# A change to a kernel

A Trainium2 kernel in raw Bass. Each change is traced through the code before it is run; then its result is given, and at the end why.

## The inputs

From the reference program:

~~~python
kernel_name = 'mk_audio_tower_d4_tok_audfeat1024_r4_0fc6c4'
~~~

The reference program's inputs, by name, type and shape:

~~~text
x: float32 [32, 375, 80]
L0_tok_W1: float32 [640, 256]
L0_tok_b1: float32 [256]
L0_tok_W2: float32 [256, 256]
L0_tok_b2: float32 [256]
L0_tok_gamma: float32 [256]
L0_tok_beta: float32 [256]
L0_attn_ln_g: float32 [256]
L0_attn_ln_b: float32 [256]
L0_attn_w_qkv: float32 [768, 256]
L0_attn_b_qkv: float32 [768]
L0_attn_w_ent: float32 [1, 256]
L0_attn_b_ent: float32 [1]
L0_attn_w_out: float32 [256, 256]
L0_attn_b_out: float32 [256]
L0_ffn_weight_int8: int8 [256, 256]
L0_ffn_weight_scale: float32 [256, 1]
L0_ffn_bias: float32 [256]
L1_attn_Wqkv: float32 [256, 768]
L1_attn_bqkv: float32 [768]
L1_attn_Wproj: float32 [256, 256]
L1_attn_bproj: float32 [256]
L1_ffn_w_freq_real: float32 [256, 256]
L1_ffn_w_freq_imag: float32 [256, 256]
L1_ffn_bias: float32 [256]
L2_attn_w_attn: float32 [256, 768]
L2_attn_w_proj: float32 [256, 256]
L2_attn_lambda_q1: float32 [8]
L2_attn_lambda_q2: float32 [8]
L2_attn_lambda_k1: float32 [8]
L2_attn_lambda_k2: float32 [8]
L2_attn_gamma: float32 [16]
L2_ffn_Wr: float32 [256, 8]
L2_ffn_W1: float32 [8, 256, 1024]
L2_ffn_W2: float32 [8, 1024, 256]
L3_attn_W_in: float32 [256, 1024]
L3_attn_conv_w: float32 [512, 4]
L3_attn_conv_b: float32 [512]
L3_attn_W_x: float32 [512, 48]
L3_attn_W_dt: float32 [16, 512]
L3_attn_b_dt: float32 [512]
L3_attn_A_log: float32 [512, 16]
L3_attn_D: float32 [512]
L3_attn_W_out: float32 [512, 256]
L3_attn_gamma: float32 [256]
L3_attn_beta: float32 [256]
L3_ffn_gw1: float32 [64, 256]
L3_ffn_gb1: float32 [64]
L3_ffn_gw2: float32 [8, 64]
L3_ffn_gb2: float32 [8]
L3_ffn_qWm: float32 [256, 256]
L3_ffn_qU: float32 [8, 256, 16]
L3_ffn_qS: float32 [8, 16]
L3_ffn_qV: float32 [8, 16, 256]
L3_ffn_qb: float32 [256]
L3_ffn_kWm: float32 [256, 256]
L3_ffn_kU: float32 [8, 256, 16]
L3_ffn_kS: float32 [8, 16]
L3_ffn_kV: float32 [8, 16, 256]
L3_ffn_kb: float32 [256]
L3_ffn_vWm: float32 [256, 256]
L3_ffn_vU: float32 [8, 256, 16]
L3_ffn_vS: float32 [8, 16]
L3_ffn_vV: float32 [8, 16, 256]
L3_ffn_vb: float32 [256]
L3_ffn_oWm: float32 [256, 256]
L3_ffn_oU: float32 [8, 256, 16]
L3_ffn_oS: float32 [8, 16]
L3_ffn_oV: float32 [8, 16, 256]
L3_ffn_ob: float32 [256]
~~~

## The kernel

This version passes the check below. Parts that the changes do not touch are left out, as marked.

~~~python
import math
from contextlib import ExitStack
import numpy as np
import concourse.bass as bass
from concourse import mybir
F32 = mybir.dt.float32
BF16 = mybir.dt.bfloat16
I8 = mybir.dt.int8
I32 = mybir.dt.int32
U32 = mybir.dt.uint32
ACT = mybir.ActivationFunctionType
ALU = mybir.AluOpType
AX = mybir.AxisListType
P = 128
B = 32
FRAMES, BANDS = 375, 80
STRIDE, WINDOW = 4, 8
T = 93
D = 256
DC = D // P
GU = 4
G = B // GU
# ... lines 23 to 26 left out
class Chain:
    def __init__(self, eng, sem, base=0):
        self.eng, self.sem, self.base = eng, sem, base
    def link(self, ins):
        self.base = self.base + 1
        ins.then_inc(self.sem, 1)
        self.eng.wait_ge(self.sem, self.base)
class Scope:
    def __init__(self, nc, name):
        self.nc, self.name, self.stack, self.semaphores = nc, name, ExitStack(), []
# ... lines 37 to 43 left out
    def sb(self, name, shape, dt=F32):
        return self.stack.enter_context(self.nc.sbuf_tensor(f"{self.name}_{name}", shape, dt))
    def ps(self, name, shape, dt=F32):
        return self.stack.enter_context(self.nc.psum_tensor(f"{self.name}_{name}", shape, dt))
    def sem(self, name):
        self.semaphores.append(self.nc.alloc_semaphore(f"{self.name}_{name}"))
        return self.semaphores[-1]
def constants(nc, top, shared):
    shared["ident"] = ident = top.sb("ident", [P, P])
# ... lines 53 to 60 stand in the diff
            @block.gpsimd
            def _(pool):
                pool.memset(ident[:, :], 0.0).then_inc(filled, 1)
                pool.memset(minus_half[:, :], -0.5).then_inc(filled, 1)
                pool.memset(blank[:, :], 0.0).then_inc(filled, 1)
                pool.wait_ge(filled, 3)
                pool.affine_select(out=ident[:, :], in_=ident[:, :], compare_op=ALU.not_equal, fill=1.0, base=0,
                                   pattern=[[-1, P]], channel_multiplier=1).then_inc(filled, 1)
# ... lines 69 to 73 left out
def tokenizer(nc, shared, dram):
    hidden, ident, minus_half = shared["hidden"], shared["ident"], shared["minus_half"]
    BLOCK = STRIDE * BANDS
    NBLK = T + 1
    rows = [P, P, BLOCK - 2 * P]
    with Scope(nc, "tok") as s:
# ... lines 80 to 86 left out
        stat = s.sb("stat", [P, DC, G, 6])
# ... lines 88 to 106 left out
        with nc.Block() as block:
# ... lines 108 to 174 left out
            def _(dve):
                with dve.Fori(0, G) as g:
                    for c in range(DC):
                        dve.wait_ge(second_relu, 2 * g + c + 1)
                        dve.bn_stats(stat[:, c, g, :], hid2[:, c, bass.ds(g * GT, GT)]).then_inc(step, 1)
                dve.wait_ge(step, 2 * G)
                steps = Chain(dve, step, 2 * G)
                for c in range(DC):
                    steps.link(dve.bn_aggr(agg[:, c, :], stat[:, c, :, :]))
# ... lines 184 to 188 left out
                dve.tensor_tensor(fold[:, 3, :], cols[:, 3, :], fold[:, 0, :], ALU.subtract).then_inc(folded, 1)
                with dve.Fori(0, G) as g:
                    for u in range(GU):
                        dve.wait_ge(turned, 4 * g + u + 1)
                        dve.tensor_copy(hidden[0:T, 4 * g + u, :], pst[0:T, u % 2, 0:D]).then_inc(placed, 1)
                        measure_dve(dve, shared, 4 * g + u, placed, 4 * g + u + 1)
            @block.gpsimd
            def _(pool):
# ... lines 197 to 209 stand in the diff
        self.spread = s.sem(prefix + "spread")
        self.rooted = s.sem(prefix + "rooted")
        self.normed = s.sem(prefix + "normed")
        self.turned = s.sem(prefix + "turned")
        self.xT_ready = s.sem(prefix + "xT_ready")
def norm_statistics_dve(dve, n, source, eps, first_only=False):
    if not n.known:
        with dve.Fori(0, G) as g:
            for u in range(GU):
                dve.bn_stats(n.stat[0:T, GU * g + u, :], source[0:T, GU * g + u, :]).then_inc(n.measured, 1)
        dve.wait_ge(n.measured, B)
    mean_e, m2_e, mean_o, m2_o = (n.stat[0:T, :, k] for k in (1, 2, 4, 5))
# ... lines 222 to 224 left out
    dve.tensor_tensor(t[1], mean_e, mean_o, ALU.subtract).then_inc(n.step, 1)
    dve.tensor_tensor(t[2], m2_e, m2_o, ALU.add).then_inc(n.step, 1)
    steps.base = 3
    dve.wait_ge(n.step, 3)
    dve.tensor_scalar(n.mean[0:T, :], t[0], 0.5, None, ALU.mult).then_inc(n.step, 1)
# ... lines 230 to 234 left out
def measure_dve(dve, shared, b, added, count):
    dve.wait_ge(added, count)
    dve.bn_stats(shared["stat"][0:T, b, :], shared["hidden"][0:T, b, :])
def norm_root_pool(pool, n, minus_half):
    pool.wait_ge(n.spread, 1)
    for part in (slice(0, GU), slice(GU, B)):
        pool.tensor_tensor(n.rstd[0:T, part], n.tmp[0:T, 0, part], minus_half[0:T, part], ALU.pow).then_inc(n.rooted, 1)
def norm_group_dve(dve, n, g, source, rounds=0):
# ... lines 243 to 247 left out
    for u in range(GU):
        b = GU * g + u
        dve.tensor_scalar(n.xn[0:T, u, :], source[0:T, b, :], n.mean[0:T, bass.ds(b, 1)], n.rstd[0:T, bass.ds(b, 1)],
                          ALU.subtract, ALU.mult).then_inc(n.normed, 1)
# ... lines 252 to 261 left out
def norm_group_act(act, n, g, banks, scale=None, shift=None):
    act.wait_ge(n.turned, GU * g + GU)
    for c in range(DC):
        act.activation(n.xT[:, c, :], banks[:, c, 0:GT], ACT.Identity,
                       bias=0.0 if shift is None else shift[:, c:c + 1],
                       scale=1.0 if scale is None else scale[:, c:c + 1]).then_inc(n.xT_ready, 1)
class Attention:
    def __init__(self, s, maps, causal, exp_scale):
# ... lines 270 to 279 left out
        self.only = s.sb("only", [P, self.variants])
# ... lines 281 to 283 left out
        self.split = s.sb("split", [P, self.split_width], BF16)
# ... lines 285 to 298 left out
        self.const_ready = s.sem("att_const")
# ... lines 300 to 338 left out
def attention_constants_pool(pool, a):
# ... lines 340 to 342 left out
    pool.memset(a.split[:, :], 0.0).then_inc(a.const_ready, 1)
    pool.wait_ge(a.const_ready, 4)
    for part in range(2):
        pool.affine_select(out=a.sel[:, :, :], in_=a.sel[:, :, :], compare_op=ALU.not_equal, fill=1.0,
                           base=-part * a.maps, pattern=[[-1, a.maps], [0, T]],
                           channel_multiplier=1).then_inc(a.const_ready, 1)
        pool.wait_ge(a.const_ready, 5 + part)
    if a.causal:
# ... lines 351 to 363 left out
        if a.merged:
            pool.affine_select(out=a.sel[:, :, :], in_=a.sel[:, :, :], compare_op=ALU.not_equal, fill=1.0,
                               base=-2 * a.maps, pattern=[[0, a.maps], [-1, T]],
                               channel_multiplier=1).then_inc(a.const_ready, 1)
def attention_constants_dve(dve, a, ident):
    rows = ident[:, :].rearrange("p (h v e) -> p v h e", h=2, v=a.variants)
# ... lines 370 to 377 left out
def attention_pool(pool, a, root=None):
# ... lines 379 to 381 left out
    def cut(b, buf, c):
# ... lines 383 to 386 left out
        pool.tensor_copy(a.k[:, buf, c, :], a.k_all[:, c, bass.ds(b * T, T)]).then_inc(a.cut_ready, 1)
# ... lines 388 to 405 left out
def attention_pe(pe, a, ident, ident16, w_out, before_out=None, extra_out=None):
# ... lines 407 to 483 left out
    def utterance(b, buf, first, last, second=False):
# ... lines 485 to 500 left out
    pe.wait_ge(a.v_ready if a.v_gated is None else a.v_gated, B)
# ... lines 502 to 531 left out
def attention_dve(dve, a, steps, contexts, add, finish=None, shared=None):
# ... lines 533 to 537 left out
    def split(b):
        dve.wait_ge(a.maxed, 2 + (b + 1) * a.units)
        dve.tensor_copy(a.split[0:T, 0:a.maps], a.negmax[0:T, :]).then_inc(a.half_split, 1)
        dve.wait_ge(a.half_split, b + 1)
        dve.tensor_tensor(a.split[0:T, a.maps:2 * a.maps], a.negmax[0:T, :], a.split[0:T, 0:a.maps],
                          ALU.subtract).then_inc(a.split_ready, 1)
        dve.wait_ge(a.split_ready, b + 1)
# ... lines 545 to 583 left out
class GroupSteps:
    def __init__(self, eng, sem, base, per):
        self.eng, self.sem, self.base, self.per = eng, sem, base, per
# ... lines 587 to 589 left out
    def link(self, ins):
        self.n += 1
        ins.then_inc(self.sem, 1)
        self.eng.wait_ge(self.sem, self.g * self.per + (self.base + self.n))
    def end(self):
        assert self.n == self.per, (self.n, self.per)
def load_rows(eng, tile, vector, sem, rows=T):
# ... lines 597 to 619 left out
def queries_keys_act(act, a, g, q_bias, k_bias):
    for kept, bank, done, ready, bias in ((a.q_all, a.ps_s, a.q_done, a.q_ready, q_bias),
                                          (a.k_all, a.ps_t, a.k_done, a.k_ready, k_bias)):
        for m in range(DC):
            act.wait_ge(done, DC * g + m + 1)
            act.activation(kept[:, m, bass.ds(g * GT, GT)], bank[:, m, 0:GT], ACT.Identity,
                           bias=0.0 if bias is None else bias[:, m:m + 1]).then_inc(ready, 1)
def gated_attention(nc, shared, dram):
    hidden, ident, ident16, minus_half = (shared[k] for k in ("hidden", "ident", "ident16", "minus_half"))
    TEMPERATURE, OUT_SCALE, EPS, EPS2 = 0.1, 0.1, 1e-5, 1e-6
    with Scope(nc, "gattn") as s:
# ... lines 631 to 641 left out
        summed = s.sb("summed", [P, D])
# ... lines 643 to 646 left out
        with nc.Block() as block:
# ... lines 648 to 691 left out
            def _(dve):
# ... lines 693 to 741 left out
                def add(b):
                    dve.wait_ge(a.out_done, b + 1)
                    dve.tensor_tensor(summed[0:T, :], a.ps_g[0:T, 0, 0:D], o_bias[0:T, :], ALU.add).then_inc(a.biased, 1)
# ... lines 745 to 749 left out
def quantised_linear(nc, shared, dram):
    hidden, ident, ident16, minus_half = (shared[k] for k in ("hidden", "ident", "ident16", "minus_half"))
    TE = T + 1
    with Scope(nc, "quant") as s:
# ... lines 754 to 771 left out
        with nc.Block() as block:
# ... lines 773 to 779 left out
            def _(pool):
# ... lines 781 to 783 left out
                pool.partition_all_reduce(most[:, 1:2], most[:, 0:1], P, bass.bass_isa.ReduceOp.max).then_inc(most_ready, 1)
# ... lines 785 to 813 left out
            def _(dve):
                norm_statistics_dve(dve, n, hidden, 1e-5)
                with dve.Fori(0, G) as g:
                    for u in range(GU):
                        b = GU * g + u
                        dve.tensor_scalar(x1[0:T, b, :], hidden[0:T, b, :], n.mean[0:T, bass.ds(b, 1)],
                                          n.rstd[0:T, bass.ds(b, 1)], ALU.subtract, ALU.mult).then_inc(x1_ready, 1)
# ... lines 821 to 836 left out
                def quantise(g):
# ... lines 838 to 844 left out
                    dve.tensor_scalar(xq[0:T, :, :], x, ROUND, None, ALU.subtract).then_inc(rounded, 1)
                def group(g, last):
# ... lines 847 to 853 left out
                    dve.tensor_tensor(y, y, bias[0:T, :].unsqueeze(1).broadcast_to(wide), ALU.add).then_inc(added, 1)
# ... lines 855 to 861 left out
def frequency_linear(nc, shared, dram):
    hidden, ident, minus_half = (shared[k] for k in ("hidden", "ident", "minus_half"))
    with Scope(nc, "freq") as s:
# ... lines 865 to 867 left out
        back = s.sb("back", [P, 2, DC, D])
# ... lines 869 to 872 left out
        summed = s.sb("summed", [P, 2, D])
        ps_t = s.ps("turned", [P, 2, 512])
        ps_y = s.ps("product", [P, 2, 512])
        w_loaded, prepared, fold_done, fold_ready, y_done, step, added = (
            s.sem(k) for k in ("w_loaded", "prepared", "fold_done", "fold_ready", "y_done", "step", "added"))
        with nc.Block() as block:
# ... lines 879 to 889 left out
            def _(act):
                act.wait_ge(w_loaded, 80)
                act.activation(minus_sin[:, :, :], dft[:, 1, :, :], ACT.Copy, scale=-1.0).then_inc(prepared, 1)
                act.activation(back[:, 0, :, :], dft[:, 0, :, :], ACT.Copy, scale=1.0 / D).then_inc(prepared, 1)
                act.activation(back[:, 1, :, :], dft[:, 1, :, :], ACT.Copy, scale=-1.0 / D).then_inc(prepared, 1)
# ... lines 895 to 900 left out
                with act.Fori(0, G) as g:
                    act.wait_ge(y_done, GU * g)
                    norm_group_act(act, n, g, ps_t)
            @block.tensor
            def _(pe):
# ... lines 906 to 925 left out
                def group(g, last):
                    pe.wait_ge(n.xT_ready, 2 * g + 2)
                    for u in range(GU):
# ... lines 929 to 937 left out
                        mm.then_inc(y_done, 1)
                over_groups(pe, group)
            @block.vector
            def _(dve):
# ... lines 942 to 945 left out
                def group(g, last):
# ... lines 947 to 949 left out
                    for u in range(GU):
                        dve.wait_ge(y_done, GU * g + u + 1)
# ... lines 952 to 962 left out
def layer1_attention(nc, shared, dram):
    hidden, ident, ident16, minus_half = (shared[k] for k in ("hidden", "ident", "ident16", "minus_half"))
    TP = 96
    qkv = nc.dram_tensor("qkv_rows", (B, 3, TP, D), F32, kind="Internal").ap()
    with Scope(nc, "rattn") as s:
# ... lines 968 to 971 left out
        rows = s.sb("rows", [P, 2, 3, D])
# ... lines 973 to 975 left out
        summed = s.sb("summed", [P, D])
        in_loaded, out_loaded, rows_clear, y_done, y_copied = (
            s.sem(k) for k in ("in_loaded", "out_loaded", "rows_clear", "y_done", "y_copied"))
# ... lines 979 to 982 left out
        with nc.Block() as block:
            @block.sync
            def _(sync):
# ... lines 986 to 1001 left out
                def group(g, j, last):
                    for u in range(GU):
                        sync.wait_ge(y_copied, 2 * GU * g + (2 * u + 2))
# ... lines 1005 to 1016 left out
            def _(act):
                def turned(kept, done, ready, g):
                    for m in range(DC):
                        act.wait_ge(done, DC * g + (m + 1))
                        act.activation(kept[:, m, bass.ds(g * GT, GT)], a.ps_t[:, m, 0:GT], ACT.Copy).then_inc(ready, 1)
                def group(g, j, last):
                    if g >= 2:
                        turned(a.q_all, a.q_done, a.q_ready, g - 2)
                    if not last:
                        act.wait_ge(y_done, GU * (g + 1))
# ... lines 1027 to 1036 left out
            def _(pe):
# ... lines 1038 to 1050 left out
                def group(g, j, last):
                    pe.wait_ge(n.xT_ready, 2 * g + 2)
                    for u in range(GU):
                        if u == GU - 1 and not last:
                            norm_group_pe(pe, n, g + 1, a.ps_s, ident)
                        if GU * g + u >= 2:
                            pe.wait_ge(y_copied, 2 * (GU * g + u - 1))
# ... lines 1058 to 1061 left out
                        mm.then_inc(y_done, 1)
# ... lines 1063 to 1073 left out
                pe.wait_ge(y_copied, 2 * B)
# ... lines 1075 to 1077 left out
            def _(dve):
# ... lines 1079 to 1089 left out
                def group(g, j, last):
                    if not last:
                        norm_group_dve(dve, n, g + 1, hidden)
                    for u in range(GU):
                        dve.wait_ge(y_done, GU * g + u + 1)
                        if GU * g + u >= 2:
                            dve.wait_ge(stored[u % 2], 32 * g + 16 * (u // 2))
                        dve.tensor_tensor(rows[0:T, u % 2, 0:2, :].rearrange("p a d -> p (a d)"), product(u, 0, 2 * D),
                                          bias[0:T, 0:2 * D], ALU.add).then_inc(y_copied, 1)
                        dve.tensor_tensor(rows[0:T, u % 2, 2, :], product(u, 1, D), bias[0:T, 2 * D:],
                                          ALU.add).then_inc(y_copied, 1)
# ... lines 1101 to 1108 left out
                def context(b, buf):
                    outputs = a.ps_o[0:T, buf, 0:HEADS * (HD + 1)].rearrange("p (h e) -> p h e", h=HEADS)
                    steps.link(dve.reciprocal(a.rden[0:T, 0, :], outputs[:, :, HD]))
                    steps.link(dve.tensor_tensor(a.ctx[0:T, buf, :].rearrange("p (h e) -> p h e", h=HEADS),
                                                 outputs[:, :, 0:HD],
                                                 a.rden[0:T, 0, :].unsqueeze(2).broadcast_to([T, HEADS, HD]), ALU.mult))
# ... lines 1115 to 1117 left out
                def add(b):
                    dve.wait_ge(a.out_done, b + 1)
                    dve.tensor_tensor(summed[0:T, :], a.ps_g[0:T, 0, 0:D], o_bias[0:T, :], ALU.add).then_inc(a.biased, 1)
                    dve.wait_ge(a.biased, b + 1)
                    dve.tensor_tensor(hidden[0:T, b, :], hidden[0:T, b, :], summed[0:T, :], ALU.add).then_inc(a.added, 1)
                dve.wait_ge(a.const_ready, attention_constants_ready(a))
                attention_dve(dve, a, steps, contexts, add, shared=shared)
def differential_attention(nc, shared, dram):
    hidden, ident, ident16, minus_half = (shared[k] for k in ("hidden", "ident", "ident16", "minus_half"))
    LAMBDA_INIT, EPS = 0.8 - 0.6 * math.exp(0.0), 1e-5
    MAPS = 2 * HEADS
    with Scope(nc, "dattn") as s:
        n = Norm(s, shared["stat"])
# ... lines 1131 to 1140 left out
        sent_clear = s.sem("sent_clear")
        LOADS = 6 + P // HD
        with nc.Block() as block:
            @block.sync
            def _(sync):
                sync.dma_start(w_qkv[:, :, :], dram["L2_attn_w_attn"].rearrange("(c p) n -> p c n", p=P)).then_inc(w_loaded, 16)
                sync.dma_start(w_out[:, :, :], dram["L2_attn_w_proj"].rearrange("(c p) n -> p c n", p=P)).then_inc(w_loaded, 16)
# ... lines 1148 to 1154 stand in the diff
                sync.wait_ge(sent_clear, 16)
            @block.gpsimd
            def _(pool):
                norm_root_pool(pool, n, minus_half)
                attention_constants_pool(pool, a)
# ... lines 1160 to 1238 left out
def choose_two_dve(dve, s, steps, score, score2d, rows, wide_shape, restart, work, chosen):
    top, hit, rank, first = work["top"], work["hit"], work["rank"], work["first"]
    flat = lambda x: x[rows, :, :].rearrange("p b e -> p (b e)")
    left = score
    for k in range(2):
        steps.link(dve.tensor_reduce(top[rows, :], left[rows, :, :], AX.X, ALU.max))
        steps.link(dve.tensor_tensor(hit[rows, :, :], left[rows, :, :],
                                     top[rows, :].unsqueeze(2).broadcast_to(wide_shape), ALU.is_equal))
        steps.link(dve.tensor_tensor_scan(flat(rank), flat(restart), flat(hit), 0.0, ALU.mult, ALU.add))
        steps.link(dve.scalar_tensor_tensor(first[k][rows, :, :], rank[rows, :, :], 1.0, hit[rows, :, :],
                                            ALU.is_equal, ALU.mult))
# ... lines 1250 to 1254 left out
def choice_buffers(s, sets, experts):
    work = {k: s.sb(f"choice_{k}", [P, sets, experts]) for k in ("hit", "rank", "left", "first0", "first1")}
    work["first"] = [work["first0"], work["first1"]]
    work["top"] = s.sb("choice_top", [P, sets])
    return work
def split_products(pe, out, w, x, start, stop):
    (w_high, w_low), (x_high, x_low) = w, x
    pe.matmul(out, w_high, x_high, start=start, stop=False)
    pe.matmul(out, w_high, x_low, start=False, stop=False)
    return pe.matmul(out, w_low, x_high, start=False, stop=stop)
EXPERTS, FFN = 8, 1024
# ... lines 1266 to 1271 stand in the diff
        w1 = s.sb("w1", [P, 2, EXPERTS, DC, FFN], BF16)
        w2 = s.sb("w2", [P, 2, EXPERTS, FC, D], BF16)
# ... lines 1274 to 1280 stand in the diff
    hidden, ident, minus_half, sent = (shared[k] for k in ("hidden", "ident", "minus_half", "sent"))
# ... lines 1282 to 1289 stand in the diff
        chosen = s.sb("chosen", [P, B, E])
        restart = s.sb("restart", [P, B, E])
        restart_e = s.sb("restart_e", [P, E, B])
        total = s.sb("total", [P, 2, B])
        lower = s.sb("lower", [P, T])
        ones = s.sb("ones", [P, T])
        count = s.sb("count", [P, 5, E])
        tile_at = s.sb("tile_at", [P, 3, TILES])
        reached = s.sb("reached", [P, TILES, E])
# ... lines 1299 to 1302 left out
        names = ("router_loaded const_ready routed logits_ready step prob_in prob_exp chosen_ready ranked slots_ready "
                 "high_ready low_ready rows_ready").split()
        sem = {k: s.sem(k) for k in names}
        (router_loaded, const_ready, routed, logits_ready, step, prob_in, prob_exp, chosen_ready, ranked, slots_ready,
         high_ready, low_ready, rows_ready) = (sem[k] for k in names)
        stage_loaded = [s.sem(f"stage_loaded{j}") for j in range(STAGES)]
        rows_sent = [s.sem(f"rows_sent{j}") for j in range(SENDING)]
# ... lines 1310 to 1315 left out
        with nc.Block() as block:
# ... lines 1317 to 1328 left out
                                       ).then_inc(stage_loaded[at], 16)
            @block.gpsimd
            def _(pool):
                pool.memset(restart[:, :, :], 1.0).then_inc(const_ready, 1)
                pool.memset(restart_e[:, :, :], 1.0).then_inc(const_ready, 1)
# ... lines 1334 to 1340 stand in the diff
                                   pattern=[[1, T]], channel_multiplier=-1).then_inc(const_ready, 1)
# ... lines 1342 to 1351 stand in the diff
            @block.scalar
            def _(act):
                def high(k):
                    act.wait_ge(stage_loaded[k % STAGES], 16 * (k // STAGES + 1))
# ... lines 1356 to 1386 left out
            def _(dve):
                norm_statistics_dve(dve, n, hidden, 1e-5, True)
                norm_group_dve(dve, n, 0, hidden)
                def low(k):
                    dve.wait_ge(high_ready, k + 1)
                    dve.tensor_tensor(weights(k, 1), stage[:, k % STAGES, :], weights(k, 0), ALU.subtract).then_inc(low_ready, 1)
# ... lines 1393 to 1405 left out
                dve.tensor_tensor(logits[rows, :, :], logits[rows, :, :], total[rows, 0, :].unsqueeze(2).broadcast_to(wide),
                                  ALU.subtract).then_inc(prob_in, 1)
# ... lines 1408 to 1410 left out
                steps.link(dve.tensor_tensor(prob[rows, :, :], prob[rows, :, :],
                                             total[rows, 1, :].unsqueeze(2).broadcast_to(wide), ALU.mult))
# ... lines 1413 to 1423 left out
                steps.link(dve.tensor_tensor(before, upto, held, ALU.subtract))
                steps.link(dve.tensor_scalar(x, upto[:, :, B - 1], 1.0 / ROWS, 0.5 - 0.5 / ROWS, ALU.mult, ALU.add))
                steps.link(dve.tensor_scalar(x, x, ROUND, None, ALU.add))
                steps.link(dve.tensor_scalar(tiles, x, ROUND, None, ALU.subtract))
                steps.link(dve.tensor_tensor_scan(ends, ones[rows, 0:E], tiles, 0.0, ALU.mult, ALU.add))
                steps.link(dve.tensor_tensor(x, ends, tiles, ALU.subtract))
                steps.link(dve.tensor_scalar(first_slot, x, float(ROWS), None, ALU.mult))
                steps.link(dve.tensor_tensor(before, before, first_slot.unsqueeze(2).broadcast_to([T, E, B]), ALU.add))
# ... lines 1432 to 1434 left out
                for k in range(2):
# ... lines 1436 to 1438 left out
                    dve.tensor_copy(slot[rows, k, :], total[rows, k, :]).then_inc(slots_ready, 1)
                    steps.link(dve.tensor_tensor(restart[rows, :, :], one_hot, prob[rows, :, :], ALU.mult))
                    steps.link(dve.tensor_reduce(share[rows, k, :], restart[rows, :, :], AX.X, ALU.add))
                tile_one, tile_number, tile_expert = (tile_at[0:1, k, :] for k in range(3))
                steps.link(dve.tensor_tensor_scan(tile_number, tile_one, tile_one, 0.0, ALU.mult, ALU.add))
                steps.link(dve.tensor_tensor(reached[0:1, :, :], tile_number.unsqueeze(2).broadcast_to([1, TILES, E]),
                                             count[0:1, 2, :].unsqueeze(1).broadcast_to([1, TILES, E]), ALU.is_gt))
                steps.link(dve.tensor_reduce(tile_expert, reached[0:1, :, :], AX.X, ALU.add))
                steps.link(dve.tensor_scalar(tile_expert, tile_expert, float(E - 1), None, ALU.min))
                steps.link(dve.tensor_copy(expert[0:1, :], tile_expert))
                dve.wait_ge(n.turned, B)
# ... lines 1450 to 1477 stand in the diff
        rows_of = lambda dram_rows, t: dram_rows[bass.ds(t * ROWS, ROWS), :].rearrange("(h p) d -> p h d", p=P)
        def over_tiles(eng, body):
            for t in range(2):
                body(t, t, False)
            with eng.Fori(1, (TILES - 1) // 2) as i:
                for j in range(2):
                    body(2 * i + j, j, False)
            body(TILES - 1, (TILES - 1) % 2, True)
        def later(t, first):
            return not isinstance(t, int) or t >= first
        with nc.Block() as block:
            @block.sync
            def _(sync):
# ... lines 1491 to 1518 stand in the diff
                    act.wait_ge(x_turned, t + 1)
                    if later(t, 2):
                        act.wait_ge(h_done, BANKS * (t - 1))
                    act.activation(x_part[:, j, 0, :, :], ps_x[:, j, :, :], ACT.Copy).then_inc(x_high, 1)
                def tile(t, j, last):
                    for q in range(BANKS):
                        act.wait_ge(h_done, BANKS * t + (q + 1))
                        if later(t, 1) or q >= 2:
                            act.wait_ge(act_low, BANKS * t + (q - 1))
                        if later(t, 2):
                            act.wait_ge(y_done, t - 1)
                        act.activation(gelu[:, q % 2, :, :], ps_h[:, q, :, :], ACT.Gelu)
                        act.activation(act1[:, j, 0, PER * q:PER * (q + 1), :], ps_h[:, q, :, :], ACT.Gelu).then_inc(act_high, 1)
                        if q == BANKS - 2 and not last:
                            take(t + 1, 1 - j)
                take(0, 0)
                over_tiles(act, tile)
            @block.tensor
            def _(pe):
                def turn(t, j):
                    pe.wait_ge(x_loaded[j], 8 * (t - j) + 16)
                    if later(t, 2):
                        pe.wait_ge(x_low, t - 1)
                    for c in range(DC):
                        for h in range(HALVES):
                            mm = pe.transpose(ps_x[:, j, c, h * P:(h + 1) * P], x_in[:, j, h, c * P:(c + 1) * P], ident[:, :])
                    mm.then_inc(x_turned, 1)
                def into_hidden(t, j):
                    e = pe.value_load(expert[0:1, bass.ds(t, 1)], min_val=0, max_val=EXPERTS - 1)
                    pe.wait_ge(x_low, t + 1)
                    for q in range(BANKS):
                        if later(t, 1):
                            pe.wait_ge(act_high, BANKS * t + (q + 1 - BANKS))
                        for f in range(PER * q, PER * (q + 1)):
                            for c in range(DC):
                                mm = split_products(pe, ps_h[:, q, f % PER, :],
                                                    [w1[:, part, bass.ds(e, 1), c, f * P:(f + 1) * P].rearrange("p a f -> p (a f)")
                                                     for part in range(2)],
                                                    [x_part[:, j, part, c, :] for part in range(2)], c == 0, c == DC - 1)
                        mm.then_inc(h_done, 1)
                def out_of_hidden(t, j):
                    e = pe.value_load(expert[0:1, bass.ds(t, 1)], min_val=0, max_val=EXPERTS - 1)
                    if later(t, 1):
                        pe.wait_ge(y_copied, t)
                    for h in range(HALVES):
                        for f in range(FC):
                            if h == 0 and f % PER == 0:
                                pe.wait_ge(act_low, BANKS * t + (f // PER + 1))
                            mm = split_products(pe, ps_y[:, j, h, :], [act1[:, j, part, f, h * P:(h + 1) * P] for part in range(2)],
                                                [w2[:, part, bass.ds(e, 1), f, :].rearrange("p a n -> p (a n)") for part in range(2)],
                                                f == 0, f == FC - 1)
                    mm.then_inc(y_done, 1)
                def tile(t, j, last):
                    into_hidden(t, j)
                    if not last:
                        turn(t + 1, 1 - j)
                    if later(t, 1):
                        out_of_hidden(t - 1, 1 - j)
                turn(0, 0)
                over_tiles(pe, tile)
                out_of_hidden(TILES - 1, (TILES - 1) % 2)
            @block.vector
            def _(dve):
# ... lines 1582 to 1592 stand in the diff
                        dve.wait_ge(act_high, BANKS * t + (q + 1))
                        at = slice(PER * q, PER * (q + 1))
                        dve.tensor_tensor(act1[:, j, 1, at, :], gelu[:, q % 2, :, :], act1[:, j, 0, at, :],
                                          ALU.subtract).then_inc(act_low, 1)
                        if q == BANKS - 2 and not last:
# ... lines 1598 to 1612 stand in the diff
                measure_dve(dve, shared, B - 1, summed, 2 * B)
def over_pairs(eng, body):
    with eng.Fori(0, G // 2 - 1) as i:
        for j in range(2):
            body(2 * i + j, j, False)
# ... lines 1618 to 1630 left out
def state_space(nc, shared, dram):
    hidden, ident, minus_half = (shared[k] for k in ("hidden", "ident", "minus_half"))
    CH, N, TAPS, RANK = 512, 16, 4, 16
    CC = CH // P
    ROWS = RANK + 2 * N
    RING, BUFS = 3, 4
# ... lines 1637 to 1639 left out
    ARTANH = [float(x) for x in fit.convert(kind=np.polynomial.Polynomial).coef]
    with Scope(nc, "ssm") as s:
        n = Norm(s, shared["stat"])
        w_in = s.sb("w_in", [P, DC, 2 * CH])
        w_tap = s.sb("w_tap", [P, TAPS, DC, CH])
        w_x = s.sb("w_x", [P, CC, ROWS])
# ... lines 1646 to 1660 left out
        two = s.sb("two", [P, 1])
# ... lines 1662 to 1682 left out
        sem = {k: s.sem(k) for k in names}
# ... lines 1684 to 1697 left out
        with nc.Block() as block:
            @block.sync
            def _(sync):
# ... lines 1701 to 1708 left out
                def store(g, j):
                    sync.wait_ge(dbc_ready, g + 1)
                    sync.dma_start(scratch[bass.ds(g, 1), :, :].rearrange("g r t -> (g r) t"),
                                   dbc[RANK:RANK + N, j, :]).then_inc(dbc_stored, 16)
# ... lines 1713 to 1727 left out
            def _(pool):
# ... lines 1729 to 1735 left out
                pool.affine_select(out=pick[:, :, :], in_=pick[:, :, :], compare_op=ALU.not_equal, fill=1.0, base=-(RANK + N),
                                   pattern=[[-1, N], [0, P]], channel_multiplier=1).then_inc(const_ready, 1)
# ... lines 1738 to 1759 left out
            def _(act):
# ... lines 1761 to 1765 left out
                def evacuate(g, j, m):
# ... lines 1767 to 1775 left out
                    elif use == "dbc":
                        used(act, c_ready, N * (g - 1))
                        used(act, dbc_stored, 16 * (g - 1))
                        act.activation(dbc[:, j, :], ps_m[0:ROWS, 0:GT], ACT.Copy).then_inc(misc_read, 1)
# ... lines 1780 to 1809 left out
                def group(g, j, last):
                    act.wait_ge(delta_ready, g + 1)
                    for k in range(N):
                        for c in range(CC):
                            act.wait_ge(scanned, CC * N * g + (8 + max(CC * k + c - (RING - 1), 0)))
# ... lines 1815 to 1904 left out
            def _(dve):
# ... lines 1906 to 1943 left out
                def epilogue(g, j):
# ... lines 1945 to 1956 left out
                    mean, apart, both = (ragg[0:T, k, :] for k in range(3))
# ... lines 1958 to 1982 left out
                def group(g, j, last):
                    started = not (isinstance(g, int) and g == 0)
                    for k in range(N):
# ... lines 1986 to 1994 left out
                        dve.tensor_tensor(hC[:, k % 2, :, :], state[:, k % 2, :, :],
                                          ps_c[:, 0:GT].unsqueeze(1).broadcast_to([P, CC, GT]), ALU.mult).then_inc(hc_ready, 1)
# ... lines 1997 to 2021 left out
def expert_attention(nc, shared, dram):
    hidden, ident, ident16, minus_half = (shared[k] for k in ("hidden", "ident", "ident16", "minus_half"))
    E, R, GH = 8, 16, 64
    Q, K, V, O = range(4)
    with Scope(nc, "eattn") as s:
# ... lines 2027 to 2052 left out
        summed = s.sb("summed", [P, D])
# ... lines 2054 to 2060 left out
        with nc.Block() as block:
# ... lines 2062 to 2095 left out
            def _(act):
# ... lines 2097 to 2118 left out
                def ranks_out(b):
                    act.wait_ge(down_o_done, b + 1)
                    act.activation(ranks_o[:, :], a.ps_g[:, 1, 0:T], ACT.Copy,
                                   scale=gated[:, O, bass.ds(b, 1)]).then_inc(a.ranks_ready, 1)
# ... lines 2123 to 2187 left out
            def _(dve):
# ... lines 2189 to 2201 left out
                dve.tensor_scalar(score[rows, 0, :], score[rows, 0, :], total[rows, 0:1], None, ALU.subtract).then_inc(gate_in, 1)
# ... lines 2203 to 2212 left out
                base = steps.base
# ... lines 2214 to 2234 left out
                def add(b):
                    dve.wait_ge(a.out_done, b + 1)
                    dve.tensor_tensor(summed[0:T, :], a.ps_g[0:T, 0, 0:D], o_bias[0:T, :], ALU.add).then_inc(a.biased, 1)
                    dve.wait_ge(a.biased, b + 1)
                    dve.tensor_tensor(hidden[0:T, b, :], hidden[0:T, b, :], summed[0:T, :], ALU.add).then_inc(a.added, 1)
# ... lines 2240 to 2245 left out
        shared = {"hidden": top.sb("hidden", [P, B, D])}
# ... lines 2247 to 2263 left out
        U, V, S = (out[f"L3_ffn_{p}{m}"] for m in "UVS")
# ... lines 2265 to 2286 left out
    return run(nc, [arrays], core_ids=[0]).results[0]["out"]
~~~

## The check

Each version is built for the chip and then run in the instruction-level simulator with its race detector on. The run must end, and the outputs must be finite and agree with the reference within bounds. A version can fail by a data race, a semaphore race, a deadlock, NaN or inf, wrong values, a read of memory that it has not written, or a refusal by the build. The simulator fills memory that was never written with NaN and refuses most reads of bytes that still belong to an earlier tile. The race detector takes semaphore waits and drains, with what follows from them, as order. Queue order serves between TensorE's matmuls and transposes, except in the row-tile case below; on another engine it does not order a compute instruction's write after an earlier compute instruction's read, whatever the distance. It also counts as data races, when nothing orders them, two engines on one PSUM bank and 32-partition quadrant, reads included; two matmuls from different row tiles of one tiling mode into one bank and quadrant; and two Pool instructions in which different Q7 cores both read or both write the same 16 partitions, the cores being counted from each operand's start partition. A wait on an engine's compute instruction covers its earlier compute instructions. Most reads of SBUF or PSUM bytes last written under another tensor's name are refused, padding included.

## Change 1, to the kernel above

~~~diff
--- before.py
+++ after.py
@@ -53,8 +53,8 @@
     shared["ident16"] = ident16 = top.sb("ident16", [P, P], BF16)
     shared["minus_half"] = minus_half = top.sb("minus_half", [P, B])
     shared["stat"] = top.sb("stat", [P, B, 6])
-    shared["blank"] = blank = top.sb("blank", [P, D])
-    shared["sent"] = nc.dram_tensor("moe_sent", (TILES * ROWS, D), F32, kind="Internal").ap()
+    shared["blank"] = blank = top.sb("blank", [P, SENT])
+    shared["sent"] = nc.dram_tensor("moe_sent", (TILES * ROWS, SENT), F32, kind="Internal").ap()
     with Scope(nc, "const") as s:
         filled = s.sem("filled")
         with nc.Block() as block:
@@ -197,13 +197,13 @@
                 pool.wait_ge(shifted, 1)
                 pool.tensor_tensor(fold[:, 1, :], fold[:, 0, :], minus_half[:, 0:DC], ALU.pow).then_inc(rooted, 1)
 class Norm:
-    def __init__(self, s, stat=None, prefix=""):
+    def __init__(self, s, stat=None, prefix="", xn=None):
         self.known = stat is not None
         self.stat = stat if self.known else s.sb(prefix + "stat", [P, B, 6])
         self.tmp = s.sb(prefix + "stat_tmp", [P, 4, B])
         self.mean = s.sb(prefix + "mean", [P, B])
         self.rstd = s.sb(prefix + "rstd", [P, B])
-        self.xn = s.sb(prefix + "xn", [P, GU, D])
+        self.xn = s.sb(prefix + "xn", [P, GU, D]) if xn is None else xn
         self.xT = s.sb(prefix + "xT", [P, DC, GT])
         self.measured = s.sem(prefix + "measured")
         self.step = s.sem(prefix + "norm_step")
@@ -1148,7 +1148,7 @@
                 for k, name in enumerate(("q1", "k1", "q2", "k2")):
                     load_rows(sync, lam[0:T, k, :], dram[f"L2_attn_lambda_{name}"], w_loaded)
                 sync.dma_start(shared["sent"].rearrange("(a p) d -> p a d", p=P),
-                               shared["blank"][:, :].unsqueeze(1).broadcast_to([P, TILES * HALVES, D])).then_inc(sent_clear, 16)
+                               shared["blank"][:, :].unsqueeze(1).broadcast_to([P, TILES * HALVES, SENT])).then_inc(sent_clear, 16)
                 for k in range(P // HD):
                     sync.dma_start(gamma[k * HD:(k + 1) * HD, 0:1], dram["L2_attn_gamma"].rearrange("(e a) -> e a", a=1)
                                    ).then_inc(w_loaded, 16)
@@ -1266,6 +1266,7 @@
 FC = FFN // P
 HALVES = 2
 ROWS = HALVES * P
+SENT = D + 4
 TILES = (2 * B * T + EXPERTS * (ROWS - 1)) // ROWS
 def mixture(nc, shared, dram):
     with Scope(nc, "moe") as s:
@@ -1274,7 +1275,7 @@
         slot = s.sb("slot", [P, 2, B], U32)
         share = s.sb("share", [P, 2, B])
         expert = s.sb("expert", [P, TILES], I32)
-        back = nc.dram_tensor("moe_back", (TILES * ROWS, D), F32, kind="Internal").ap()
+        back = nc.dram_tensor("moe_back", (1 + 2 * B * T + TILES * ROWS, D), F32, kind="Internal").ap()
         dispatch(nc, shared, dram, w1, w2, slot, share, expert)
         expert_tiles(nc, shared, w1, w2, slot, share, expert, back)
 def dispatch(nc, shared, dram, w1, w2, slot, share, expert):
@@ -1282,8 +1283,10 @@
     E = EXPERTS
     JOBS, STAGES, SENDING = 4 * E, 4, GU
     with Scope(nc, "route") as s:
-        n = Norm(s, shared["stat"])
+        sent_rows = s.sb("sent_rows", [P, SENDING, 2, SENT])
+        n = Norm(s, shared["stat"], xn=sent_rows[:, :, 0, 0:D])
         w_router = s.sb("w_router", [P, DC, E])
+        home = s.sb("home", [P, B, 2])
         stage = s.sb("stage", [P, STAGES, FFN])
         logits = s.sb("logits", [P, B, E])
         prob = s.sb("prob", [P, B, E])
@@ -1334,7 +1337,10 @@
                 pool.memset(lower[:, :], 1.0).then_inc(const_ready, 1)
                 pool.memset(ones[:, :], 1.0).then_inc(const_ready, 1)
                 pool.memset(tile_at[:, 0, :], 1.0).then_inc(const_ready, 1)
-                pool.wait_ge(const_ready, 5)
+                pool.memset(sent_rows[:, :, :, D:], 0.0).then_inc(const_ready, 1)
+                pool.iota(home[:, :, :], [[2 * T, B], [1, 2]], base=1, channel_multiplier=2,
+                          allow_small_or_imprecise_dtypes=True).then_inc(const_ready, 1)
+                pool.wait_ge(const_ready, 7)
                 pool.memset(restart[:, :, 0:1], 0.0).then_inc(const_ready, 1)
                 pool.memset(restart_e[:, :, 0:1], 0.0).then_inc(const_ready, 1)
                 pool.affine_select(out=lower[:, :], in_=lower[:, :], compare_op=ALU.is_ge, fill=0.0, base=-1,
@@ -1342,10 +1348,10 @@
                 norm_root_pool(pool, n, minus_half)
                 pool.wait_ge(slots_ready, 2)
                 for b in range(B):
-                    pool.wait_ge(rows_ready, b + 1)
+                    pool.wait_ge(rows_ready, 2 * b + 2)
                     for k in range(2):
                         pool.indirect_dma_start(sent, bass.IndirectOffsetOnAxis(slot[0:T, k, b:b + 1], 0),
-                                                n.xn[0:T, b % SENDING, :], None, bounds_check=TILES * ROWS - 1
+                                                sent_rows[0:T, b % SENDING, k, :], None, bounds_check=TILES * ROWS - 1
                                                 ).then_inc(rows_sent[b % SENDING], 16)
                 for at in range(SENDING):
                     pool.wait_ge(rows_sent[at], 32 * B // SENDING)
@@ -1450,28 +1456,32 @@
                 for b in range(B):
                     if b >= SENDING:
                         dve.wait_ge(rows_sent[b % SENDING], 32 * (b // SENDING))
-                    dve.tensor_scalar(n.xn[rows, b % SENDING, :], hidden[rows, b, :], n.mean[rows, b:b + 1], n.rstd[rows, b:b + 1],
-                                      ALU.subtract, ALU.mult).then_inc(rows_ready, 1)
+                    dve.tensor_copy(sent_rows[rows, b % SENDING, :, D], home[rows, b, :]).then_inc(rows_ready, 1)
+                    dve.tensor_scalar(sent_rows[rows, b % SENDING, :, 0:D], hidden[rows, b, :].unsqueeze(1).broadcast_to([T, 2, D]),
+                                      n.mean[rows, b:b + 1], n.rstd[rows, b:b + 1], ALU.subtract, ALU.mult).then_inc(rows_ready, 1)
                     if G + 2 + b < JOBS:
                         low(G + 2 + b)
                 dve.wait_ge(low_ready, JOBS)
 def expert_tiles(nc, shared, w1, w2, slot, share, expert, back):
     hidden, ident, sent = (shared[k] for k in ("hidden", "ident", "sent"))
     BANKS, PER = 4, FC // 4
-    RING = 8
+    RING = 6
     with Scope(nc, "tiles") as s:
-        x_in = s.sb("x_in", [P, 2, HALVES, D])
+        x_in = s.sb("x_in", [P, 2, HALVES, SENT])
+        home = s.sb("home", [P, 4, HALVES], U32)
+        spare = s.sb("spare", [P, TILES, HALVES])
+        stray = s.sb("stray", [P, HALVES])
         x_part = s.sb("x_part", [P, 2, 2, DC, ROWS], BF16)
         gelu = s.sb("gelu", [P, 2, PER, ROWS])
         act1 = s.sb("act1", [P, 2, 2, FC, ROWS], BF16)
         y = s.sb("y", [P, 2, HALVES, D])
-        got = s.sb("got", [P, RING, D])
+        got = s.sb("got", [P, RING, 2, D])
         ps_x = s.ps("xturned", [P, 2, DC, ROWS])
         ps_h = s.ps("hidden", [P, BANKS, PER, ROWS])
         ps_y = s.ps("product", [P, 2, HALVES, D])
-        names = "x_turned x_high x_low h_done act_high act_low y_done y_copied summed".split()
+        names = "x_turned x_high x_low stray_ready home_ready spare_ready h_done act_high act_low y_done y_copied summed".split()
         sem = {k: s.sem(k) for k in names}
-        x_turned, x_high, x_low, h_done, act_high, act_low, y_done, y_copied, summed = (sem[k] for k in names)
+        x_turned, x_high, x_low, stray_ready, home_ready, spare_ready, h_done, act_high, act_low, y_done, y_copied, summed = (sem[k] for k in names)
         x_loaded = [s.sem(f"x_loaded{j}") for j in range(2)]
         y_stored = [s.sem(f"y_stored{j}") for j in range(2)]
         got_loaded = [s.sem(f"got_loaded{j}") for j in range(RING)]
@@ -1491,28 +1501,30 @@
                 def load(t, j):
                     if later(t, 2):
                         sync.wait_ge(x_turned, t - 1)
+                        sync.wait_ge(home_ready, t - 1)
                     sync.dma_start(x_in[:, j, :, :], rows_of(sent, t)).then_inc(x_loaded[j], 16)
-                def store(t, j):
-                    sync.wait_ge(y_copied, t + 2)
-                    sync.dma_start(rows_of(back, t), y[:, j, :, :]).then_inc(y_stored[j], 16)
                 load(0, 0)
                 load(1, 1)
-                for t in range(TILES):
-                    if t < TILES - 2:
-                        load(t + 2, t % 2)
-                    if t:
-                        store(t - 1, (t - 1) % 2)
-                store(TILES - 1, (TILES - 1) % 2)
+                for t in range(TILES - 2):
+                    load(t + 2, t % 2)
+                for j in range(2):
+                    sync.wait_ge(y_stored[j], 16 * HALVES * ((TILES + 1 - j) // 2))
+                for b in range(B):
+                    if b >= RING:
+                        sync.wait_ge(summed, 2 * (b - RING) + 2)
+                    sync.dma_start(got[0:T, b % RING, :, :].rearrange("p k d -> p (k d)"),
+                                   back[1 + 2 * b * T:1 + 2 * (b + 1) * T, :].rearrange("(p k) d -> p (k d)", k=2)
+                                   ).then_inc(got_loaded[b % RING], 16)
             @block.gpsimd
             def _(pool):
-                for j in range(2):
-                    pool.wait_ge(y_stored[j], 16 * ((TILES + 1 - j) // 2))
-                for m in range(2 * B):
-                    if m >= RING:
-                        pool.wait_ge(summed, m - RING + 1)
-                    pool.indirect_dma_start(got[0:T, m % RING, :], None, back,
-                                            bass.IndirectOffsetOnAxis(slot[0:T, m % 2, m // 2:m // 2 + 1], 0),
-                                            bounds_check=TILES * ROWS - 1).then_inc(got_loaded[m % RING], 16)
+                pool.iota(spare[:, :, :], [[ROWS, TILES], [P, HALVES]], base=1 + 2 * B * T, channel_multiplier=1,
+                          allow_small_or_imprecise_dtypes=True).then_inc(spare_ready, 1)
+                for t in range(TILES):
+                    pool.wait_ge(home_ready, t + 1)
+                    pool.wait_ge(y_copied, t + 2)
+                    for h in range(HALVES):
+                        pool.indirect_dma_start(back, bass.IndirectOffsetOnAxis(home[:, t % 4, h:h + 1], 0), y[:, t % 2, h, :], None,
+                                                bounds_check=2 * B * T + TILES * ROWS).then_inc(y_stored[t % 2], 16)
             @block.scalar
             def _(act):
                 def take(t, j):
@@ -1582,11 +1594,17 @@
                 dve.sem_inc(y_copied, 1)
                 def take(t, j):
                     dve.wait_ge(x_high, t + 1)
+                    if t >= 4:
+                        dve.wait_ge(y_stored[j], 16 * HALVES * (t // 2 - 1))
+                    dve.scalar_tensor_tensor(stray[:, :], x_in[:, j, :, D], 0.0, spare[:, t, :], ALU.is_equal, ALU.mult
+                                             ).then_inc(stray_ready, 1)
+                    dve.wait_ge(stray_ready, t + 1)
+                    dve.tensor_tensor(home[:, t % 4, :], x_in[:, j, :, D], stray[:, :], ALU.add).then_inc(home_ready, 1)
                     dve.tensor_tensor(x_part[:, j, 1, :, :], ps_x[:, j, :, :], x_part[:, j, 0, :, :], ALU.subtract).then_inc(x_low, 1)
                 def keep(t, j):
                     dve.wait_ge(y_done, t + 1)
                     if later(t, 2):
-                        dve.wait_ge(y_stored[j], 8 * (t - j))
+                        dve.wait_ge(y_stored[j], 16 * HALVES * (t // 2))
                     dve.tensor_copy(y[:, j, :, :], ps_y[:, j, :, :]).then_inc(y_copied, 1)
                 def tile(t, j, last):
                     for q in range(BANKS):
@@ -1598,15 +1616,17 @@
                             take(t + 1, 1 - j)
                     if later(t, 1):
                         keep(t - 1, 1 - j)
+                dve.wait_ge(spare_ready, 1)
                 take(0, 0)
-                over_tiles(dve, tile)
+                for t in range(TILES):
+                    tile(t, t % 2, t == TILES - 1)
                 keep(TILES - 1, (TILES - 1) % 2)
                 for m in range(2 * B):
                     b, k = m // 2, m % 2
-                    dve.wait_ge(got_loaded[m % RING], 16 * (m // RING + 1))
+                    dve.wait_ge(got_loaded[b % RING], 16 * (b // RING + 1))
                     if k:
                         dve.wait_ge(summed, m)
-                    dve.scalar_tensor_tensor(hidden[0:T, b, :], got[0:T, m % RING, :], share[0:T, k, b:b + 1], hidden[0:T, b, :],
+                    dve.scalar_tensor_tensor(hidden[0:T, b, :], got[0:T, b % RING, k, :], share[0:T, k, b:b + 1], hidden[0:T, b, :],
                                              ALU.mult, ALU.add).then_inc(summed, 1)
                     if k == 0 and b:
                         measure_dve(dve, shared, b - 1, summed, m)
~~~

### Trace

1. The diff in order.
   - `blank` and DRAM `sent` widen from 256 to `SENT` = 260 columns, and the clear's broadcast follows.
   - `Norm` can take a given `xn`.
   - `back` grows to 1 + 2·32·93 + 31·256 = 13889 rows.
   - `dispatch` gains `sent_rows` and `home`, a Pool memset and an iota on `const_ready` (wait 5 becomes 7), and two `rows_ready` increments per utterance.
   - `expert_tiles` has `RING` 6, `home`, `spare`, `stray`, a wider `got` and three semaphores.
   - Sync's `store` becomes a Pool scatter into `back`, and Pool's gather becomes direct sync loads.
   - DVE's tile loop is unrolled, with new `y_stored` targets.

2. Clear. `(a p) d -> p a d` gives [128, 62, 260] on both sides. `blank[:, :]` is memset whole under its own name, so columns 256..259 of `sent` begin at 0. Whether another scope slices `blank` by its full width stands in left-out lines; that stays open.

3. `const_ready`. Before the change it totalled 5 + 3 = 8; now it totals 7 + 3 = 10. The consumers' waits are in left-out lines and the diff does not alter them. Would a literal 8 now pass before the `restart_e` memset and the `lower` select? Those finish before `norm_root_pool` in Pool's program. `norm_group_dve(dve, n, 0, hidden)` reads `rstd`, which Pool writes with `rooted`. The wait itself is among lines 230 to 234, but reading `rstd` across engines needs one. A wait on that Pool instruction covers the constants. DVE's uses in choosing and scanning come later, and PE's use of `lower` needs `chosen` from DVE. A stale 8 therefore still leaves the data ordered, and all increments come from one engine in one sequence.

4. `sent_rows` against `xn`. The view `[:, :, 0, 0:D]` has shape [128, 4, 256], as the old buffer did. The memset touches only `D:`. PE's reads of the last group end before `dve.wait_ge(n.turned, B)`, which precedes the sending loop.

5. Sending loop.
   - b = 0: the copy writes [93, 2] from `home`, and `tensor_scalar` writes [93, 2, 256] from a zero-step input. `rows_ready` is 2, and Pool waits for 2.
   - b = 4: DVE waits `rows_sent[0]` ≥ 32, which is both DMAs of b = 0.
   - b = 31: DVE waits `rows_sent[3]` ≥ 224, seven earlier pairs, and Pool waits `rows_ready` ≥ 64.
   - The added copy sits behind the same wait as its neighbour, and their bytes are disjoint. Columns 257..259 come from the memset, so all 260 are written before the DMA reads them.

6. Index values. `home` = 1 + 186b + 2p + k runs from 1 to 1 + 5766 + 184 + 1 = 5952. `spare` = 5953 + 256t + 128h + p ends at 5953 + 7680 + 128 + 127 = 13888, equal to the bounds check and to the last row of `back`. An empty row carries 0, so `(x == 0) * spare` supplies its index; an occupied row adds 0. Every scatter row is unique, as the Trainium skill's DMA page demands of indices within one DMA. Values are far below 2^24, so the fp32 sum stored as U32 is exact.

7. `x_in`. `load(2, 0)` waits `x_turned` ≥ 1 and `home_ready` ≥ 1: tile 0's transpose and tile 0's home read. The stray read precedes the home instruction on DVE and is covered. `load(30, 0)` waits 29 on both, tile 28. DVE's first read follows `x_high`, which follows `x_turned`, which follows PE's `x_loaded` wait.

8. `stray` is one buffer. Can take(t+1) overwrite it while home(t) reads it, given that DVE queue order does not protect that pair? take(t+1) stands after waits on `act_high` of tile t. ACT's instruction waits `h_done` of tile t, and PE waits `x_low` ≥ t + 1 for it. That increment belongs to a DVE instruction after home(t), so the read is covered. The read after write is held by `stray_ready` ≥ t + 1.

9. `home` slots. take(4) waits `y_stored[0]` ≥ 32, tile 0's two scatters. take(5) waits `y_stored[1]` ≥ 32, tile 1. take(30) waits `y_stored[0]` ≥ 448, the fourteen even tiles 0..26; tile 26 used slot 2. Could tile t − 2's scatter fill the count early? It needs `y_copied` ≥ t, which keep(t − 2) gives after take(t) inside tile(t − 1). It is not issued yet, so the wait cannot be met by it.

10. `y`. keep(2) waits `y_stored[0]` ≥ 32, keep(3) `y_stored[1]` ≥ 32, keep(30) ≥ 480, fifteen even tiles before it. Pool's scatter t waits `home_ready` ≥ t + 1 and `y_copied` ≥ t + 2; with the initial `sem_inc` keep(t) brings exactly that. Pool waits only on things DVE did earlier, and DVE waits only for tiles already copied, so no cycle forms. `spare_ready` orders the iota before all uses.

11. Final loads. Sync waits 32·16 = 512 and 32·15 = 480, matching 16 even and 15 odd tiles. b = 0 reads rows 1..186 as [93, 512]; b = 31 reads 5767..5952. Each assigned token row has been scattered once, so no unwritten row is read. b = 6 waits `summed` ≥ 2, both sums of b = 0; b = 31 waits ≥ 52, through b = 25. DVE waits `got_loaded[b % 6]` ≥ 16·(b//6 + 1), one DMA in flight per semaphore. `measure_dve` keeps its old counts.

12. Space in the tiles scope, bytes per partition.
   - `hidden` 32768, `ident` 512, `ident16` 256, `minus_half` 128, `stat` 768, `blank` 1040: 35472.
   - `w1` and `w2` 131072; `slot`, `share`, `expert` 636: running total 167180.
   - `x_in` 4160, `home` 32, `spare` 248, `stray` 8, `x_part` 4096, `gelu` 4096, `act1` 16384, `y` 4096, `got` 12288: 45408.
   - Total 212588 against about 212,800. It fits by about 200; rounding to 32 bytes costs 36.

13. Space in the route scope. `sent_rows` 8320, norm buffers 3744, `w_router` 64, `home` 256, `stage` 16384, five 1024-byte arrays 5120, `total` to `reached` 2524, choice buffers 5248: 41660, reaching 208840. That leaves about 4,000 bytes for any buffers in lines 1299 to 1302, which are left out. The printed lines show no overflow.

14. Weighing. No printed access is unordered, unwritten or out of bounds. The riskiest new access is the reuse of `stray`, closed by `pe.wait_ge(x_low, t + 1)` through `h_done` and `act_high`. The remaining doubts are the near-full SBUF and any full-width use of `blank` elsewhere. The forecast is a pass.

Verdict before the run: it passes the check (chance of passing: 82 in 100).

### Result

The version passed the check. It also gave the right result on a Trainium2 chip.

## Why change 1 passed

A near version failed with a data race:

~~~text
RaceCondition: Single-core race (core 0)
WRITE(moe_back) without proper synchronization with prior op WRITE(moe_back) that updates tiles_y_stored1 to 16, but this WRITE only waited on tiles_y_stored1 >= 0 since its last clear or decrement (138 increments before that are not counted). Both are SDMA packets (numbered per (queue, engine) ring, over the whole run, in the order their producers registered them): prior is packets on SWDGE queue 0 (qPoolDynamic) engines 3,4,5,6,7,8,9,10,11,12,13,14,15 (#66 on engine 0); current is packets on SWDGE queue 0 (qPoolDynamic) engines 0,1,2,3,4,5,6,7,8,9,10,11,12,13,14,15 (#67 on engine 0): the two [cut]
[cut]
~~~

From that version to this one (the hunks that bear on the fault; 3 others are left out):

~~~diff
--- before.py
+++ after.py
@@ -1276,5 +1276,5 @@
         share = s.sb("share", [P, 2, B])
         expert = s.sb("expert", [P, TILES], I32)
-        back = nc.dram_tensor("moe_back", (1 + 2 * B * T, D), F32, kind="Internal").ap()
+        back = nc.dram_tensor("moe_back", (1 + 2 * B * T + TILES * ROWS, D), F32, kind="Internal").ap()
         dispatch(nc, shared, dram, w1, w2, slot, share, expert)
         expert_tiles(nc, shared, w1, w2, slot, share, expert, back)
@@ -1516,4 +1518,6 @@
             @block.gpsimd
             def _(pool):
+                pool.iota(spare[:, :, :], [[ROWS, TILES], [P, HALVES]], base=1 + 2 * B * T, channel_multiplier=1,
+                          allow_small_or_imprecise_dtypes=True).then_inc(spare_ready, 1)
                 for t in range(TILES):
                     pool.wait_ge(home_ready, t + 1)
@@ -1521,5 +1525,5 @@
                     for h in range(HALVES):
                         pool.indirect_dma_start(back, bass.IndirectOffsetOnAxis(home[:, t % 4, h:h + 1], 0), y[:, t % 2, h, :], None,
-                                                bounds_check=2 * B * T).then_inc(y_stored[t % 2], 16)
+                                                bounds_check=2 * B * T + TILES * ROWS).then_inc(y_stored[t % 2], 16)
             @block.scalar
             def _(act):
@@ -1593,5 +1597,8 @@
                     if t >= 4:
                         dve.wait_ge(y_stored[j], 16 * HALVES * (t // 2 - 1))
-                    dve.tensor_copy(home[:, t % 4, :], x_in[:, j, :, D]).then_inc(home_ready, 1)
+                    dve.scalar_tensor_tensor(stray[:, :], x_in[:, j, :, D], 0.0, spare[:, t, :], ALU.is_equal, ALU.mult
+                                             ).then_inc(stray_ready, 1)
+                    dve.wait_ge(stray_ready, t + 1)
+                    dve.tensor_tensor(home[:, t % 4, :], x_in[:, j, :, D], stray[:, :], ALU.add).then_inc(home_ready, 1)
                     dve.tensor_tensor(x_part[:, j, 1, :, :], ps_x[:, j, :, :], x_part[:, j, 0, :, :], ALU.subtract).then_inc(x_low, 1)
                 def keep(t, j):
~~~

The place most easily broken is the scatter into `back`. `sent` is cleared to 0 and real rows carry an index of at least 1, so every padding slot arrives with index 0. The near version copied that straight into `home`, so every padding slot aimed at row 0 of `back`. Scatters issue back to back: between the two halves of a tile nothing waits on `y_stored`. The message reports that: a `WRITE(moe_back)` that had waited only on `tiles_y_stored1 >= 0` while a prior `WRITE(moe_back)` takes it to 16. The prior write, which takes the count to 16, is the first half of tile 1; the current one is likely its second half (#66 and #67 are adjacent). Row 0 is the only row two scatters can share, though the message is cut and names no row.

This version removes the shared row. `(x == 0) * spare` followed by `ALU.add` sends each empty slot to 5953 + 256t + 128h + p, at most 13888, while real rows use 1 to 5952. `back` has 13889 rows and `bounds_check` is 13888. No two scatters meet, so they need no wait between them. The rule comes from the message and the check's text; the Trainium skill's DMA page adds that nothing orders DMAs across the engines.

Row 0 was never read, since the loads start at `1 + 2 * b * T`. Harm on a chip from the near version is therefore not evident, and no chip run of it is shown.

The trace in hindsight. The forecast was right. Step 6 decided it: it recounts the real range, the spare range and the last row correctly, and concludes "Every scatter row is unique". It leans on uniqueness within one DMA and does not say that successive scatters are unordered, which is the hazard the near version met; step 14 ranks `stray` as riskier.

Step 12 is false in "rounding to 32 bytes costs 36": `blank` at 1040 bytes also rounds up by 16, so the listed buffers cost 52. The total of 212588 against about 212,800 stands.

Step 3 rested on left-out `const_ready` waits, step 2 on unseen uses of `blank`, step 13 on buffers in left-out lines. The pass settles these for the checker: no race, refusal or lack of space arose.

To carry over. When a gather is turned into a scatter whose padding slots share a default index, check that every slot of every unordered scatter has its own destination row, even a row nobody reads, and that the tensor and `bounds_check` cover those rows.
